# A change to a kernel

A Trainium2 kernel in raw Bass. Each change is traced through the code before it is run; then its result is given, and at the end why.

## The inputs

From the reference program:

~~~python
kernel_name = 'mk_flamingo_gated_d1_seqx_r8_a998d9'
~~~

The reference program's inputs, by name, type and shape:

~~~text
x: float32 [4, 256, 256]
ctx_1024: float32 [4, 256, 128]
g_xattn: float32 [1]
g_ffn: float32 [1]
L0_xattn_in_proj_w: float32 [256, 128]
L0_xattn_conv_w: float32 [256, 4]
L0_xattn_conv_b: float32 [256]
L0_xattn_x_proj_w: float32 [40, 256]
L0_xattn_dt_proj_w: float32 [256, 8]
L0_xattn_dt_proj_b: float32 [256]
L0_xattn_A_log: float32 [256, 16]
L0_xattn_D: float32 [256]
L0_ffn_gate_w: float32 [256, 8]
L0_ffn_w0: float32 [8, 256, 512]
L0_ffn_w1: float32 [8, 256, 512]
L0_ffn_wo: float32 [8, 512, 256]
L0_ffn_decoder_segment_ids: int32 [4, 256]
L0_ffn_decoder_positions: int32 [4, 256]
~~~

## The kernel

This version passes the check below. Parts that the changes do not touch are left out, as marked.

~~~python
from contextlib import ExitStack
import numpy as np
import concourse.bass as bass
from concourse import mybir
F32 = mybir.dt.float32
F32R = mybir.dt.float32r
I32 = mybir.dt.int32
U32 = mybir.dt.uint32
ALU = mybir.AluOpType
ACT = mybir.ActivationFunctionType
AX_X = mybir.AxisListType.X
P = 128
B, L, DX = 4, 256, 256
DM, DI, DS, DC, DR = 128, 256, 16, 4, 8
E, MH, TOPK = 8, 512, 2
TOK = B * L
NBLK = TOK // P
NQ = 2
QB = B // NQ
QT = QB * L
QBLK = QT // P
NT = NQ * DS * 2
SLOTS = (TOK * TOPK - E) // P + E
# ... lines 24 to 34 stand in the diff
EARLY = len(SPLIT_AT)
# ... lines 36 to 42 stand in the diff
C_RING = 4
def build(nc, x, ctx_1024, g_xattn, g_ffn, in_proj_w, conv_w, conv_b, x_proj_w, dt_proj_w, dt_proj_b,
          A_log, D, gate_w, w0, w1, wo, out):
    stack = ExitStack()
    with stack:
        def sb(name, shape, dt=F32):
            return stack.enter_context(nc.sbuf_tensor(name, shape, dt))
# ... lines 50 to 54 left out
        WO = sb("WO", [P, E, 4, DX])
# ... lines 56 to 61 left out
        ctx_sb = early_part(NBLK * DM).rearrange("p (t d) -> p t d", t=NBLK)
        ctxT = early_part(B * (L + DC - 1)).rearrange("p (b l) -> p b l", b=B)
        tapw = early_part(2 * DC * DM).rearrange("p (h k d) -> p h k d", h=2, k=DC)
        tapwT = early_part(2 * DC * P).rearrange("p (h k e) -> p h k e", h=2, k=DC)
        sp_relu, sp_ln, sp_rest = ([early_part(QT) for h in range(2)] for _ in range(3))
# ... lines 67 to 82 left out
        at_dA = nc.sbuf_base
        dA = sb("dA", [P, 2, QT])
        at_states = nc.sbuf_base
        states = sb("states", [P, RING, QT])
        at_hC = nc.sbuf_base
# ... lines 88 to 96 left out
        ones = sb("ones", [P, P])
        scaled_id = sb("scaled_id", [P, P])
        before = sb("before", [P, P])
# ... lines 100 to 107 left out
        tg = sb("tg", [P, 2])
        stats = sb("stats", [P, 2, NBLK, 6])
        mv = sb("mv", [P, 2, NBLK, 2])
        vare = sb("vare", [P, 2, NBLK])
        std = sb("std", [P, 2, NBLK])
        rstd = sb("rstd", [P, 2, NBLK])
        nmr = sb("nmr", [P, NBLK])
        eps_col = sb("eps_col", [P, 1])
        gate_sb = sb("gate_sb", [P, 2, E])
        lg = sb("lg", [P, QT])
        xproj_sb = lg[0:DR + 2 * DS, 0:DX]
        diag_D = lg[:, DX:2 * DX].rearrange("p (h e) -> p h e", h=2)
        ended = lg[:, 0:SLOTS * E].rearrange("p (s e) -> p s e", e=E)
        gc, gc_gz = sb("gc", [P, 2, E]), sb("gc_gz", [P, 2, E])
        base = sb("base", [P, NBLK, E])
# ... lines 123 to 158 stand in the diff
        hid = dA
# ... lines 160 to 169 stand in the diff
        WO_hi, WO_lo = ([overlay(f"{n}{i}", [P, 4, DX], at + b * 4 * DX * 4) for i, at in enumerate((at_u, at_xs))]
                        for n, b in (("WO_hi", 0), ("WO_lo", 1)))
        xT_hi, xT_lo = ([t[:, i, :, :] for i in range(2)] for t in (xT_hi_t, xT_lo_t))
        W0_hi, W1_hi = overlay("W0_hi", [P, E, 2, MH], at_W0_hi), overlay("W1_hi", [P, E, 2, MH], at_W1_hi)
        W0_lo, W1_lo = overlay("W0_lo", [P, E, 2, MH], at_W), overlay("W1_lo", [P, E, 2, MH], at_W + E * 2 * MH * 4)
        y_tile = [lg[:, i * DX:(i + 1) * DX] for i in range(2)]
# ... lines 176 to 178 left out
        PY = stack.enter_context(nc.psum_tensor("PY", [P, 2, QT], F32))
# ... lines 180 to 191 left out
        LOGITS, RANKS = ((bank[7], bank[7]), (bank[0], bank[1])), bank[2]
        COUNT = bank[5]
        TABLE = bank[3]
        x_rows = nc.dram_tensor("x_rows", [TOK, DX], F32, kind="Internal").ap()
        ld = {n: sem("ld_" + n) for n in ("ctx", "inw", "convw", "small", "cols", "gate", "A", "x0", "x1", "gates", "w0", "w1", "wo")}
        consts = sem("consts")
# ... lines 198 to 209 left out
        exp_done, dbu_done, scan_done, hc_done, y_done = map(sem, ("exp_done", "dbu_done", "scan_done", "hc_done", "y_done"))
        row_i_ok = sem("row_i_ok")
        x_stored, row_hot_ok, slot_id_ok, table_ps, y_at_ok, x_at_ok = map(
            sem, ("x_stored", "row_hot_ok", "slot_id_ok", "table_ps", "y_at_ok", "x_at_ok"))
        x2_ok, stats2_ok, ln_var2, rstd2_ok, nmr2_ok, xn_ok, logit_ps = map(
            sem, ("x2_ok", "stats2_ok", "ln_var2", "rstd2_ok", "nmr2_ok", "xn_ok", "logit_ps"))
        gc_ok, xT_turned, xT_kept, base_ps, base_kept = map(
            sem, ("gc_ok", "xT_turned", "xT_kept", "base_ps", "base_kept"))
        route, mask_ok, rank_ps, egap_ok, slots_ok = map(
            sem, ("route", "mask_ok", "rank_ps", "egap_ok", "slots_ok"))
# ... lines 220 to 223 left out
        nmr2_pool, mean_neg = sem("nmr2_pool"), sem("mean_neg")
# ... lines 225 to 233 left out
        slot_hot_ok, wts_ok, slot_w_ok, w_at_ps, w_at_ok = map(sem, ("slot_hot_ok", "wts_ok", "slot_w_ok", "w_at_ps", "w_at_ok"))
# ... lines 235 to 246 left out
        def _(sp):
            sp.dma_start(ctx_sb.rearrange("p (b r) d -> p b r d", r=2), ctx_1024.rearrange("b (p r) d -> p b r d", p=P)).then_inc(ld["ctx"], 16)
            sp.dma_start(inw, in_proj_w.rearrange("(p h) d -> p h d", p=P)).then_inc(ld["inw"], 16)
            for q in range(NQ):
                sp.dma_start(xs[:, q * QBLK:(q + 1) * QBLK, :].rearrange("p (b r) d -> p b r d", r=2),
                             x[q * QB:(q + 1) * QB].rearrange("b (p r) d -> p b r d", p=P)).then_inc(ld[f"x{q}"], 16)
            sp.dma_start(gate_sb[:, :, :], gate_w.rearrange("(p k) e -> p k e", p=P)).then_inc(ld["gate"], 16)
            sp.dma_start(Aneg[:, :, :], A_log.rearrange("(p h) n -> p h n", p=P)).then_inc(ld["A"], 16)
            for i, gv in enumerate((g_xattn, g_ffn)):
                sp.dma_start(gates[:, i:i + 1], gv.rearrange("(a n) -> a n", a=1).to_broadcast((P, 1))).then_inc(ld["gates"], 16)
            sp.wait_ge(ld["small"], 16 * 2)
            sp.wait_ge(ld["cols"], 16 * 3)
            sp.wait_ge(ld["gate"], 16)
            sp.wait_ge(ld["x1"], 16)
            for e in range(E):
                sp.dma_start(W1[:, e, :, :], w1[e].rearrange("(k p) m -> p k m", p=P)).then_inc(ld["w1"], 16)
            for e in range(E):
                sp.dma_start(W0[:, e, :, :], w0[e].rearrange("(k p) m -> p k m", p=P)).then_inc(ld["w0"], 16)
            def store_rows(q):
                sp.wait_ge(xn_ok, QBLK * (q + 1))
                sp.dma_start(x_rows[q * QT:(q + 1) * QT, :].rearrange("(b p r) d -> p b r d", p=P, r=2),
                             xn[:, q * QBLK:(q + 1) * QBLK, :].rearrange("p (b r) d -> p b r d", r=2)).then_inc(x_stored, 16)
            def store_pair(b):
                sp.wait_ge(xn_ok, 2 * b + 2)
                sp.dma_start(x_rows[b * L:(b + 1) * L, :].rearrange("(p r) d -> p r d", r=2), xn[:, 2 * b:2 * b + 2, :]).then_inc(x_stored, 16)
            def store_x2(q):
                sp.wait_ge(x2_ok, QB + q)
                if q:
                    sp.wait_ge(x2_dve, 1)
                sp.dma_start(out[q * QT:(q + 1) * QT, :].rearrange("(b p r) d -> p b r d", p=P, r=2),
                             xs[:, q * QBLK:(q + 1) * QBLK, :].rearrange("p (b r) d -> p b r d", r=2)).then_inc(stored, 16)
            def load_WO(n):
# ... lines 279 to 297 stand in the diff
        def _(pool):
            pool.memset(ident[:, :], 0.0).then_inc(consts, 1)
            pool.wait_ge(consts, 1)
            pool.affine_select(out=ident[:, :], in_=ident[:, :], compare_op=ALU.not_equal, fill=1.0, base=0,
                               pattern=[[-1, P]], channel_multiplier=1).then_inc(consts, 1)
            pool.memset(BC[:, :, :].bitcast(F32), 0.0).then_inc(consts, 1)
            pool.wait_ge(consts, 2)
            pool.tensor_tensor(sel[:, :], ident[:, BC_HI:BC_HI + 2 * DS], ident[:, BC_LO:BC_LO + 2 * DS], ALU.add).then_inc(sel_ok, 1)
            pool.memset(ones[:, :], 1.0).then_inc(consts, 1)
            pool.memset(before[:, :], 0.0).then_inc(consts, 1)
            pool.memset(carry[:, :, :], 1.0).then_inc(consts, 1)
            pool.wait_ge(consts, 6)
# ... lines 310 to 324 stand in the diff
            pool.memset(iota_k[:, :, 0:1], -1.0).then_inc(consts, 1)
            pool.memset(eps_col[:, :], EPS).then_inc(eps_ok, 1)
            pool.memset(neg_id[:, :], 0.0).then_inc(neg_ok, 1)
            pool.wait_ge(neg_ok, 1)
            pool.affine_select(out=neg_id[:, :], in_=neg_id[:, :], compare_op=ALU.not_equal, fill=-1.0, base=0,
                               pattern=[[-1, P]], channel_multiplier=1).then_inc(neg_ok, 1)
            pool.wait_ge(ld["cols"], 16 * 3)
            pool.wait_ge(small_ok, 3)
            for h in range(2):
                pool.tensor_scalar(diag_D[:, h, :], ident[:, :], cols[:, 2, h:h + 1], None, ALU.mult).then_inc(diag_ok, 1)
            pool.wait_ge(relu_act, 1)
            pool.wait_ge(rest_ok, 2)
            pool.tensor_tensor(sp_relu[1], sp_relu[1], sp_rest[1], ALU.subtract).then_inc(base_pool, 1)
            def drive_input(c):
                pool.wait_ge(delta_copied, c - 1)
                pool.wait_ge(u_ok, 2 * NQ)
                pool.tensor_tensor(du[c], delta[c], u[:, c // 2, c % 2, :], ALU.mult).then_inc(du_pool, 1)
            def lower(i):
                pool.wait_ge(W_hi_ok, i + 1)
                pool.tensor_tensor(lo_part(i), whole_part(i), hi_part(i), ALU.subtract).then_inc(W_lo_pool, 1)
            def times_C(at, end):
                for n in range(at, end):
# ... lines 347 to 351 left out
                    pool.tensor_tensor(hC[:, n % 2, :], states[:, n % RING, :], C_rep[:, pair % C_RING, :], ALU.mult).then_inc(hc_done, 1)
                    if n in SPLIT_AT:
                        lower(SPLIT_AT.index(n))
                    if n == MEAN_AT:
                        pool.wait_ge(rstd2_ok, 1)
                        pool.tensor_tensor(nmr[:, 0:QBLK], mv[:, 1, 0:QBLK, 0], rstd[:, 1, 0:QBLK], ALU.mult).then_inc(mean_neg, 1)
                        pool.wait_ge(mean_neg, 1)
                        pool.tensor_scalar(nmr[:, 0:QBLK], nmr[:, 0:QBLK], -1.0, None, ALU.mult).then_inc(nmr2_pool, 1)
# ... lines 360 to 375 left out
            for s in range(SLOTS):
# ... lines 377 to 381 left out
                pool.indirect_dma_start(out=out, out_offset=bass.IndirectOffsetOnAxis(ap=y_at[:, s:s + 1], axis=0),
                                        in_=y_tile[s % 2], in_offset=None, compute_op=ALU.add).then_inc(y_out[s % 2], 16)
        @block.scalar
        def _(act):
# ... lines 386 to 393 left out
            act.wait_ge(ctxT_ps, 2 * QB * NQ)
            act.wait_ge(ctxT_ok, 1)
            act.activation(ctxT[:, QB:, DC - 1:].rearrange("p b (l r) -> p b r l", r=2),
                           bank[5].rearrange("p (b r l) -> p b r l", b=QB, r=2), ACT.Copy).then_inc(ctxT_act, 1)
# ... lines 398 to 416 left out
            act.wait_ge(ld["gates"], 32)
            act.activation(tg[:, :], gates[:, :], ACT.Tanh).then_inc(tanh_ok, 1)
            act.wait_ge(dt_w_made, 1)
            act.activation(dt_w.rearrange("p h e -> p (h e)"), dt_w_ps, ACT.Copy).then_inc(dt_w_ok, 1)
            for h in range(2):
# ... lines 422 to 428 stand in the diff
            def x2_out(b):
                act.wait_ge(x2_ps, b + 1)
                act.activation(xs[:, 2 * b:2 * b + 2, :].rearrange("p t d -> p (t d)"), PZ[b % QB][:, :], ACT.Copy).then_inc(x2_ok, 1)
            def delta_out(c):
                act.wait_ge(delta_ps, c - 1)
# ... lines 434 to 439 left out
            def base_out(q):
                act.wait_ge(base_ps, q + 1)
                act.activation(base[:, q * QBLK:(q + 1) * QBLK, :].rearrange("p t e -> p (t e)"), PZ[0][:, 0:QBLK * E], ACT.Copy).then_inc(base_kept, 1)
# ... lines 443 to 485 left out
            def rows_hi(q):
                act.wait_ge(xd_ps, q + 1)
                act.wait_ge(consts, 3)
                act.activation(BC[0:BC_LO + 2 * DS, q, :], XD[q], ACT.Copy).then_inc(bc_hi, 1)
            def spread_C(pair):
                act.wait_ge(c_ps, pair + 1)
                if pair >= C_RING:
                    act.wait_ge(hc_done, 2 * (pair - C_RING + 1))
                act.activation(C_rep[:, pair % C_RING, :], BCR[(pair + 1) % 2], ACT.Copy).then_inc(c_ok, 1)
            def decay(at, end):
                for n in range(at, end):
                    q, pair, h = n // (2 * DS), n // 2, n % 2
                    for i in range(2 * NQ):
                        if n == X_OUT_AT[i]:
                            x_out(i // 2, i % 2)
                    if n == BASE_OUT_AT:
                        base_out(0)
                    if n in DELTA_AT:
                        delta_out(2 + DELTA_AT.index(n))
                    if n == ROOT_AT:
                        root(0)
                    if n in X2_OUT_AT:
                        x2_out(X2_OUT_AT.index(n))
                    if n in SPLIT_AT:
                        if n == SPLIT_AT[0]:
                            act.wait_ge(ld["w1"], 16 * E)
                        if SPLITS[SPLIT_AT.index(n)] == (0, 0, 0):
                            act.wait_ge(ld["w0"], 16 * E)
                            act.wait_ge(delta_copied, 2)
                            act.wait_ge(one_plus, 2 * NQ)
# ... lines 516 to 521 stand in the diff
                    if n >= 2:
                        act.wait_ge(scan_done, n - 1)
                    act.activation(DEC[n % 2].rearrange("p (b l) -> p b l", b=QB)[:, :, 1:L],
                                   delta[2 * q + h].rearrange("p (b l) -> p b l", b=QB)[:, :, 1:L],
                                   ACT.Exp, scale=Aneg[:, h, pair % DS:pair % DS + 1]).then_inc(exp_done, 1)
                    if n == 0:
# ... lines 528 to 560 left out
            positive(3)
            decay(9, 10)
            magnitude(3)
            decay(10, 12)
            exponent(3)
            plus_one(3)
# ... lines 567 to 581 stand in the diff
            for i in range(EARLY + 9, len(SPLITS)):
                upper(i)
            root(1)
            normed(range(QBLK, NBLK))
            act.wait_ge(gap_ok, 1)
            act.activation(egap[:, :], gap[:, :], ACT.Exp).then_inc(egap_ok, 1)
            act.preload_act_table_set("silu_and_others")
            act.wait_ge(ld["wo"], 16 * E)
            act.wait_ge(x_stored, 16 * (NQ + 1))
            act.wait_ge(stored, 16 * NQ)
            def xT_out(s, i):
# ... lines 593 to 595 left out
                act.activation(xT_hi[i].rearrange("p k t -> p (k t)"), bank[6][:, i * DX:(i + 1) * DX], ACT.Copy).then_inc(xT_ok, 1)
# ... lines 597 to 646 left out
        def _(pe):
            pe.wait_ge(consts, 2)
# ... lines 649 to 700 left out
            pe.wait_ge(consts, 4)
# ... lines 702 to 706 left out
            def spread_B(pair):
# ... lines 708 to 710 left out
                pe.matmul(BCR[pair % 2], sel[:, pair % DS:pair % DS + 1].to_broadcast((P, P)), BC[:, pair // DS, :], start=True, stop=True).then_inc(b_ps, 1)
            def spread_C(pair):
                pe.wait_ge(bc_lo, pair // DS + 1)
                if pair:
                    pe.wait_ge(dbu_done, 2 * pair)
                pe.matmul(BCR[(pair + 1) % 2], sel[:, DS + pair % DS:DS + pair % DS + 1].to_broadcast((P, P)), BC[:, pair // DS, :], start=True, stop=True).then_inc(c_ps, 1)
# ... lines 717 to 777 left out
            def router(q, h):
                pe.wait_ge(gc_ok, 3)
                pe.wait_ge(gz_ok, 2 * q + h + 1)
                if not q:
                    pe.wait_ge(x2_ok, QB)
                for r in range(QBLK):
                    at = h * 64 + r * E
# ... lines 785 to 787 left out
            def ranks():
                pe.wait_ge(mask_ok, 1)
                pe.matmul(RANKS[:, 0:E * NBLK], before[:, :], mask[:, :, :].rearrange("p e t -> p (e t)"), start=True, stop=False)
                pe.wait_ge(mask_sum, 1)
                pe.matmul(COUNT[:, 0:E], ones[:, :], upto[:, :, NBLK - 1], start=True, stop=True).then_inc(count_ps, 1)
                pe.matmul(RANKS[:, 0:E * NBLK], ones[:, :], upto[:, :, :].rearrange("p e t -> p (e t)"), start=False, stop=True).then_inc(rank_ps, 1)
            pe.wait_ge(sel_ok, 1)
            pe.wait_ge(consts, 7)
# ... lines 796 to 810 left out
            at = RAW_AT
            for c in (2, 3):
                for part in range(3):
                    through(at, SUM_AT[c - 2][part] + 1)
                    delta_sum(c, part)
                    at = SUM_AT[c - 2][part] + 1
# ... lines 817 to 836 left out
            through(ROUTER_AT[1] + 1, TURN_X_AT[3] + 1)
            turn_x(1, 1)
            at = TURN_X_AT[3] + 1
            for r in range(QBLK):
                through(at, BASE_AT[1 + r // 2] + 1)
                base_logits(1, r)
                at = BASE_AT[1 + r // 2] + 1
            through(at, ADD_NEXT_AT + 1)
            add_x(1, 1)
            through(ADD_NEXT_AT + 1, NT)
            def fill(place, to):
                for _ in range(FILL[place]):
                    pe.matmul(to, W1_hi[:, 0, 0, 0:P], W1_hi[:, 0, 0, :], start=True, stop=True)
            def gated_rows(r, h):
                pe.wait_ge(gz_ok, 2 + h + 1)
                x2 = PZ[r][:, :].rearrange("p (l e h) -> p l h e", l=2, h=2)
                for l in range(2):
                    mm = pe.matmul(x2[:, l, h, :], z_cols[:, QBLK + 2 * r + h, l, :], scaled_id[:, :],
                                   start=(r == 0), stop=(r == 0 or (h == 1 and l == 1)))
                if h:
                    mm.then_inc(x2_ps, 1)
            pe.wait_ge(scan_done, NT)
# ... lines 859 to 878 stand in the diff
                        fill("rows", PD[1][:, :])
                    pe.wait_ge(row_hot_ok, j // 4 + 1)
                mm = pe.matmul(TABLE[:, 0:COLS], row_hot[:, j, :], slot_id[:, j, :], start=(j == 0), stop=(j == n - 1))
            mm.then_inc(table_ps, 1)
            fill("weights", PD[1][:, :])
            pe.wait_ge(slot_w_ok, 2)
            for j in range(n):
                if j and j % 4 == 0:
                    fill("table", PD[1][:, :])
                mm = pe.matmul(bank[5][:, 0:2 * COLS].rearrange("p (i s) -> p i s", i=2), row_hot[:, j, :], slot_w[:, :, j, :], start=(j == 0), stop=(j == n - 1))
            mm.then_inc(w_at_ps, 1)
            def x_turn(s, i, loaded):
# ... lines 891 to 893 left out
                for k in range(2):
                    mm = pe.transpose(bank[6][:, i * DX + k * P:i * DX + (k + 1) * P], x_tile[i][:, k * P:(k + 1) * P], ident[:, :])
                mm.then_inc(xT_ps, 1)
            def product(hi, lo, dest, i, expert, done, split=None):
                terms = [(x, w, k) for x, w in ((xT_hi, hi), (xT_hi, lo), (xT_lo, hi)) for k in range(2)]
                for n, (x, w, k) in enumerate(terms):
# ... lines 900 to 956 left out
            pe.wait_ge(W_lo_pool, EARLY)
            pe.wait_ge(W_hi_ok, len(SPLITS))
# ... lines 959 to 980 left out
        def _(dve):
# ... lines 982 to 984 left out
            for k in range(DC):
                dve.tensor_scalar(tapw[:, 1, k, :], inw[:, 1, :], convw[:, 1, k:k + 1], None, ALU.mult).then_inc(tapw_ok, 1)
            dve.wait_ge(ctxT_ps, 2 * QB)
            dve.tensor_copy(ctxT[:, 0:QB, DC - 1:].rearrange("p b (l r) -> p b r l", r=2),
                            bank[4].rearrange("p (b r l) -> p b r l", b=QB, r=2)).then_inc(ctxT_ok, 1)
            dve.memset(xprojT[:, :, 0:BC_HI], 0.0).then_inc(small_ok, 1)
            def first_stats(q):
                base = q * (2 * QBLK + 1)
# ... lines 993 to 996 left out
                dve.wait_ge(stats_ok, base + QBLK)
                for i in range(q * QBLK, (q + 1) * QBLK):
                    dve.bn_aggr(mv[:, 0, i, :], stats[:, 0, i, :]).then_inc(stats_ok, 1)
                dve.wait_ge(stats_ok, base + 2 * QBLK)
                dve.tensor_scalar(vare[:, 0, cut], mv[:, 0, cut, 1], EPS, None, ALU.add).then_inc(stats_ok, 1)
            def first_mean(q):
                cut = slice(q * QBLK, (q + 1) * QBLK)
                dve.wait_ge(rstd_ok, q + 1)
                dve.scalar_tensor_tensor(out=nmr[:, cut], in0=mv[:, 0, cut, 0], scalar=-1.0, in1=rstd[:, 0, cut],
                                         op0=ALU.mult, op1=ALU.mult).then_inc(nmr_ok, 1)
# ... lines 1007 to 1020 left out
            def centred_gate():
                dve.wait_ge(smallT_ps, 2)
                dve.wait_ge(consts, 2)
                dve.scalar_tensor_tensor(out=gc[:, :, :], in0=gate_sum.rearrange("p (o e) -> p o e", o=1).to_broadcast((P, 2, E)), scalar=-1.0 / DX,
                                         in1=gate_sb[:, :, :], op0=ALU.mult, op1=ALU.add).then_inc(gc_ok, 1)
                dve.wait_ge(gc_ok, 1)
                dve.wait_ge(tanh_ok, 1)
                dve.tensor_scalar(gc_gz[:, :, :], gc[:, :, :], tg[:, 0:1], None, ALU.mult).then_inc(gc_ok, 1)
                dve.tensor_scalar(scaled_id[:, :], ident[:, :], tg[:, 0:1], None, ALU.mult).then_inc(gc_ok, 1)
            def rows_lo(q):
                dve.wait_ge(bc_hi, q + 1)
                rows = slice(BC_LO, BC_LO + 2 * DS)
                dve.tensor_tensor(BC[rows, q, :], XD[q][rows, :], BC[rows, q, :], ALU.subtract).then_inc(bc_lo, 1)
            def magnitude(c):
                dve.wait_ge(relu_ok, c + 1)
                dve.scalar_tensor_tensor(out=sp_exp[c], in0=sp_relu[c], scalar=-2.0, in1=DRAW[c], op0=ALU.mult, op1=ALU.add).then_inc(abs_ok, 1)
            def relu(c):
                dve.wait_ge(draw_ps, c + 1)
                dve.wait_ge(ld["cols"], 16 * 3)
                dve.tensor_scalar(sp_relu[c], DRAW[c], cols[:, 1, c % 2:c % 2 + 1], 0.0, ALU.add, ALU.max).then_inc(relu_ok, 1)
            def rounding(c):
                if c < 2:
                    dve.wait_ge(sp_exp_ok, c + 1)
                    dve.tensor_scalar(sp_rest[c], sp_exp[c], 1.0, None, ALU.add).then_inc(one_plus, 1)
                dve.wait_ge(one_plus, c + 1)
                dve.scalar_tensor_tensor(out=sp_rest[c], in0=sp_rest[c] if c < 2 else DRAW[c], scalar=1.0, in1=sp_exp[c],
                                         op0=ALU.subtract, op1=ALU.subtract).then_inc(rest_ok, 1)
            def delta_sum(c):
# ... lines 1049 to 1053 left out
                dve.tensor_tensor(delta[c], sp_relu[c], sp_ln[c], ALU.add).then_inc(delta_ok, 1)
            def drive_input(c):
                dve.wait_ge(delta_ok, c + 1)
                dve.tensor_tensor(du[c], delta[c], u[:, c // 2, c % 2, :], ALU.mult).then_inc(du_ok, 1)
# ... lines 1058 to 1061 left out
            for i in range(2):
                dve.memset(DEC[i].rearrange("p (b l) -> p b l", b=QB)[:, :, 0:1], 0.0).then_inc(dec_clear, 1)
            rounding(0)
            dve.wait_ge(rest_ok, 1)
            dve.tensor_tensor(sp_relu[0], sp_relu[0], sp_rest[0], ALU.subtract).then_inc(base_ok, 1)
# ... lines 1067 to 1069 left out
            dve.tensor_scalar(Aneg[:, :, :], Aneg[:, :, :], -1.0, None, ALU.mult).then_inc(Aneg_ok, 1)
            drive_input(0)
            rounding(1)
            def drive(n):
# ... lines 1074 to 1076 left out
                if n >= RING:
                    dve.wait_ge(hc_done, n - RING + 1)
                dve.tensor_tensor(states[:, n % RING, :], BCR[pair % 2], du[2 * q + h], ALU.mult).then_inc(dbu_done, 1)
            def scan(n):
                dve.wait_ge(exp_done, n + 1)
                dve.wait_ge(dbu_done, n + 1)
                dve.tensor_tensor_scan(states[:, n % RING, :], DEC[n % 2], states[:, n % RING, :], 0.0,
                                       ALU.mult, ALU.add).then_inc(scan_done, 1)
# ... lines 1085 to 1089 left out
            def gated(q, h):
                it = 2 * q + h
                dve.wait_ge(y_done, NT // NQ * q + 2 * DS - 1 + h)
                dve.wait_ge(zs_ok, QBLK * q + QB * (h + 1) if q else QBLK)
# ... lines 1094 to 1096 left out
                dve.tensor_tensor(zh, PY[:, h, :].rearrange("p (r l) -> p r l", r=QB), zh, ALU.mult).then_inc(gz_ok, 1)
            def row_stat(i):
                if i // 2 == QB:
                    dve.wait_ge(x2_dve, 1)
                else:
                    dve.wait_ge(x2_ok, i // 2 + 1 if i < QBLK else QB + 1)
                dve.bn_stats(stats[:, 1, i, :], xs[:, i, :]).then_inc(stats2_ok, 1)
            def residual():
                dve.wait_ge(x2_ps, QB + 1)
                rows = xs[:, QBLK:QBLK + 2, :].rearrange("p t d -> p (t d)")
                dve.tensor_tensor(rows, PZ[0][:, :], rows, ALU.add).then_inc(x2_dve, 1)
# ... lines 1108 to 1110 left out
            def variance(q):
                base = q * 2 * QBLK
                dve.wait_ge(stats2_ok, base + QBLK)
                for i in range(q * QBLK, (q + 1) * QBLK):
                    dve.bn_aggr(mv[:, 1, i, :], stats[:, 1, i, :]).then_inc(stats2_ok, 1)
            def normed(q):
                cut = slice(q * QBLK, (q + 1) * QBLK)
                dve.wait_ge(rstd2_ok, NQ)
                dve.scalar_tensor_tensor(out=nmr[:, cut], in0=mv[:, 1, cut, 0], scalar=-1.0, in1=rstd[:, 1, cut],
                                         op0=ALU.mult, op1=ALU.mult).then_inc(nmr2_ok, 1)
            steps = [0]
            def link(ins):
                ins.then_inc(route, 1)
                steps[0] += 1
                dve.wait_ge(route, steps[0])
            def mark(ins):
                ins.then_inc(route, 1)
                steps[0] += 1
                return steps[0]
            def need(step):
                dve.wait_ge(route, step)
            def logits_of(q):
                cut = slice(q * QBLK, (q + 1) * QBLK)
                dve.wait_ge(base_kept, q + 1)
                for h in range(2):
# ... lines 1136 to 1138 left out
                    dve.tensor_tensor(logits[:, cut, :].rearrange("p t e -> p (t e)"), LOGITS[q][h][:, h * 64:h * 64 + QBLK * E],
                                      (logits if h else base)[:, cut, :].rearrange("p t e -> p (t e)"), ALU.add).then_inc(logits_ok, 1)
            def best_two(q):
                dve.wait_ge(logits_ok, 2 * q + 2)
                for r in range(q * QBLK, (q + 1) * QBLK):
                    found = mark(dve.max(top[:, r, :], logits[:, r, :]))
                need(found)
                for r in range(q * QBLK, (q + 1) * QBLK):
# ... lines 1147 to 1158 stand in the diff
            def lower(parts):
                for i in parts:
# ... lines 1161 to 1213 stand in the diff
            scan(0)
            delta_sum(1)
            drive_input(1)
            drive(1)
            through(1, LOW_AT)
            rows_lo(1)
            first_mean(1)
            through(LOW_AT, 8)
# ... lines 1222 to 1225 left out
            gated(0, 0)
            through(GATE_AT[0], GATE_AT[1])
            gated(0, 1)
            at = GATE_AT[1]
            for i in range(QBLK):
                through(at, STATS_AT[i])
                row_stat(i)
                at = STATS_AT[i]
            through(at, STATS_AT[QBLK])
            variance(0)
            through(STATS_AT[QBLK], LOGITS_AT)
            logits_of(0)
            through(LOGITS_AT, NT)
            dve.wait_ge(c_ok, NT // 2)
            dve.wait_ge(y_done, NT - 2)
            dve.wait_ge(scan_done, NT)
            dve.tensor_tensor(hC[:, 1, :], states[:, (NT - 1) % RING, :], C_rep[:, (NT // 2 - 1) % C_RING, :], ALU.mult).then_inc(last_hc, 1)
            best_two(0)
            gated(1, 0)
            gated(1, 1)
            logits_of(1)
            chosen_two(best_two(1))
            link(dve.tensor_tensor(gap[:, :], top[:, :, 1], top[:, :, 0], ALU.subtract))
            residual()
            row_stats(1, 0)
            places()
# ... lines 1252 to 1274 stand in the diff
            expert = mark(dve.tensor_scalar(slot_f[:, :], slot_f[:, :], float(E - 1), None, ALU.min))
            need(expert)
            dve.tensor_copy(slot_tab[:, :], slot_f[:, :]).then_inc(slots_ok, 1)
            dve.scalar_tensor_tensor(out=y_at[:, :], in0=TABLE[:, 0:COLS], scalar=-1.0, in1=spare[:, :],
                                     op0=ALU.add, op1=ALU.add).then_inc(y_at_ok, 1)
            def split_x(s, i):
                dve.wait_ge(xT_ok, s + 1)
                dve.tensor_tensor(xT_lo[i].rearrange("p k t -> p (k t)"), bank[6][:, i * DX:(i + 1) * DX],
                                  xT_hi[i].rearrange("p k t -> p (k t)"), ALU.subtract).then_inc(xT_split, 1)
            def hidden(s, i):
                dve.wait_ge(silu_ok, s + 1)
                dve.wait_ge(u_ps, s + 1)
                dve.tensor_tensor(hid[:, i, :], bank[2 + i][:, :], hid[:, i, :], ALU.mult).then_inc(hid_ok, 1)
            def split_hidT(s, i):
                dve.wait_ge(hidT_ok, s + 1)
                dve.tensor_tensor(hidT_lo[:, :, :].rearrange("p k t -> p (k t)"), bank[4 + i],
                                  hidT_hi[:, :, :].rearrange("p k t -> p (k t)"), ALU.subtract).then_inc(hidT_split, 1)
            def split_WO(s, i):
                expert = dve.value_load(slot_tab[0:1, bass.ds(s, 1)], min_val=0, max_val=E - 1)
                for h in range(2):
                    cut = slice(2 * h, 2 * h + 2)
                    dve.wait_ge(WO_ok, 2 * s + h + 1)
                    dve.tensor_tensor(WO_lo[i][:, cut, :].rearrange("p k n -> p (k n)"),
                                      WO[:, bass.ds(expert, 1), cut, :].rearrange("p o k n -> p (o k n)"),
                                      WO_hi[i][:, cut, :].rearrange("p k n -> p (k n)"), ALU.subtract).then_inc(WO_split, 1)
            split_x(0, 0)
            dve.wait_ge(w_at_ps, 1)
            dve.tensor_copy(w_at[:, :], bank[5][:, 0:COLS]).then_inc(w_at_ok, 1)
            dve.wait_ge(w_at_ok, 1)
            dve.tensor_tensor(w_at[:, :], w_at[:, :], bank[5][:, COLS:2 * COLS], ALU.add).then_inc(w_at_ok, 1)
# ... lines 1305 to 1343 left out
~~~

## The check

Each version is built for the chip and then run in the instruction-level simulator with its race detector on. The run must end, and the outputs must be finite and agree with the reference within bounds. A version can fail by a data race, a semaphore race, a deadlock, NaN or inf, wrong values, a read of memory that it has not written, or a refusal by the build. The simulator fills memory that was never written with NaN and refuses most reads of bytes that still belong to an earlier tile.

## Change 1, to the kernel above

~~~diff
--- before.py
+++ after.py
@@ -24,11 +24,12 @@
 EPS = 1e-5
 GATE_AT = (34, 35)
 SUM_AT, DELTA_AT, DU_AT = ((11, 13, 15), (17, 18, 19)), (20, 24), (22, 29)
-TURN_X_AT, X_OUT_AT, BASE_AT, BASE_OUT_AT = (25, 25, 46, 54), (30, 30, 51, 59), (31, 60, 61), 36
+TURN_X_AT, X_OUT_AT, BASE_AT, BASE_OUT_AT = (25, 25, 46, 53), (30, 30, 51, 58), (31, 59, 60), 36
 ADD_X_AT, ADD_GZ_AT, X2_OUT_AT = (37, 38), (39, 40), (44, 45)
-ROUTER_AT, LOGITS_AT, STATS_AT, MEAN_AT = (47, 48), 53, (46, 47, 48, 49, 51), 57
-ADD_NEXT_AT = 62
-RAW_AT, LOW_AT, ROOT_AT = 4, 3, 54
+ROUTER_AT, LOGITS_AT, STATS_AT, MEAN_AT = (47, 48), 52, (46, 47, 48, 49, 51), 55
+ADD_NEXT_AT = 61
+NORMED_AT = (59, 61, 62, 63)
+RAW_AT, LOW_AT, ROOT_AT = 4, 3, 53
 UNROLL = 6
 SPLITS = tuple((w, e, k) for w, experts in ((1, range(6)), (0, range(E)), (1, range(6, E))) for e in experts for k in range(2))
 SPLIT_AT = (3, 6, 9, 12, 15, 18, 24, 26, 31, 33, 36, 39, 41, 44, 47, 49, 52, 54)
@@ -36,7 +37,7 @@
 UPPER_AT = (50, 53, 56, 57, 59, 60, 62)
 LATE = tuple(range(EARLY, EARLY + 8)) + (28, 29, 26, 27, 30, 31)
 GATE_LOW, UP_LOW = {3: 2, 4: 4, 5: 6, 6: 8, 7: 12}, {6: 10, 7: 14}
-FILL = {"gated": 3, "mask": 3, "places": 17, "rows": 1, "weights": 6, "table": 1, "turn": 3}
+FILL = {"placing": 10, "placed": 8, "rows": 1, "weights": 6, "table": 1, "turn": 3}
 COLS = SLOTS + SLOTS % 2
 BC_HI, BC_LO = 32, 64
 RING = 4
@@ -123,36 +124,36 @@
         logits = sb("logits", [P, NBLK, E])
         top = sb("top", [P, NBLK, 8])
         topi = sb("topi", [P, NBLK, 8], U32)
-        iota_e = sb("iota_e", [P, QBLK, E])
-        result_id = sb("result_id", [P, NQ, TOPK, QBLK])
+        iota_e = sb("iota_e", [P, NBLK, E])
+        result_id = sb("result_id", [P, TOPK, NBLK])
         iota_row = sb("iota_row", [P, P])
         spare_id = sb("spare_id", [P, 1])
-        hot = sb("hot", [P, NQ, TOPK, QBLK, E])
+        hot = sb("hot", [P, TOPK, NBLK, E])
         mask = sb("mask", [P, E, NBLK])
         rank = sb("rank", [P, NBLK, E])
         carry = sb("carry", [P, E, NBLK])
         upto = sb("upto", [P, E, NBLK])
         iota_k = sb("iota_k", [P, E, NBLK])
         over = sb("over", [P, E, NBLK])
-        tiles = sb("tiles", [P, E])
-        tile_end = sb("tile_end", [P, E])
-        first_slot = sb("first_slot", [P, E])
+        tiles = sb("tiles", [P, 1 + E])
+        tile_ends = sb("tile_ends", [P, 1 + E])
+        first_slot, tile_end = tile_ends[:, 0:E], tile_ends[:, 1:1 + E]
         iota_s = sb("iota_s", [P, SLOTS, E])
         iota_c = sb("iota_c", [P, 1, COLS])
         slot_f = sb("slot_f", [P, SLOTS])
         slot_tab = sb("slot_tab", [P, SLOTS], I32)
-        picked = sb("picked", [P, NQ, TOPK, QBLK, E])
-        rank_f = sb("rank_f", [P, NQ, TOPK, QBLK])
-        rank_i = sb("rank_i", [P, NQ, TOPK, QBLK], U32)
-        row_i = sb("row_i", [P, NQ, TOPK, QBLK], U32)
-        tile_i = sb("tile_i", [P, NQ, TOPK, QBLK], U32)
+        picked = sb("picked", [P, TOPK, NBLK, E])
+        rank_f = sb("rank_f", [P, TOPK * NBLK])
+        rank_i = sb("rank_i", [P, TOPK * NBLK], U32)
+        row_i = sb("row_i", [P, TOPK * NBLK], U32)
+        tile_i = sb("tile_i", [P, TOPK * NBLK], U32)
         spare = sb("spare", [P, COLS])
         y_at = sb("y_at", [P, COLS], U32)
         x_at = sb("x_at", [P, COLS], U32)
         gap = sb("gap", [P, NBLK])
         egap = sb("egap", [P, NBLK])
         eden = sb("eden", [P, NBLK])
-        wts = sb("wts", [P, NQ, TOPK, QBLK])
+        wts = sb("wts", [P, TOPK, NBLK])
         w_at = sb("w_at", [P, COLS])
         sp_exp = [dA[:, h, :] for h in range(2)] + [tapwT[:, h, :, :].rearrange("p k e -> p (k e)") for h in range(2)]
         delta, du = ([t[:, q, h, :] for q in range(NQ) for h in range(2)] for t in (delta_sb, du_sb))
@@ -160,10 +161,10 @@
         def overlay(name, shape, offset):
             return nc.alloc_sbuf_tensor_at(name, shape, F32R, offset=offset)
         x_tile = [hC[:, 0, i * DX:(i + 1) * DX] for i in range(2)]
-        row_hot = overlay("row_hot", [P, NQ * TOPK * QBLK, P], at_states)
-        slot_w = overlay("slot_w", [P, 2, NQ * TOPK * QBLK, COLS], at_dA)
-        w_hi, w_lo = (overlay(name, [P, NQ * TOPK * QBLK], at_dA + (6 + i) * 512) for i, name in enumerate(("w_hi", "w_lo")))
-        slot_id = overlay("slot_id", [P, NQ * TOPK * QBLK, COLS], at_hC + 2 * DX * 4)
+        row_hot = overlay("row_hot", [P, TOPK * NBLK, P], at_states)
+        slot_w = overlay("slot_w", [P, 2, TOPK * NBLK, COLS], at_dA)
+        w_hi, w_lo = (overlay(name, [P, TOPK * NBLK], at_dA + (6 + i) * 512) for i, name in enumerate(("w_hi", "w_lo")))
+        slot_id = overlay("slot_id", [P, TOPK * NBLK, COLS], at_hC + 2 * DX * 4)
         xT_hi_t = overlay("xT_hi", [P, 2, 2, P], at_states + QT * 4)
         xT_lo_t = overlay("xT_lo", [P, 2, 2, P], at_states)
         hidT_hi, hidT_lo = (overlay(n, [P, 4, P], at_states + b * QT * 4) for n, b in (("hidT_hi", 2), ("hidT_lo", 3)))
@@ -279,19 +280,18 @@
                 for e in range(2 * n, 2 * n + 2):
                     sp.dma_start(WO[:, e, :, :], wo[e].rearrange("(k p) n -> p k n", p=P)).then_inc(ld["wo"], 16)
             store_x2(0)
-            sp.wait_ge(hc_done, NT - 1)
+            sp.wait_ge(dbu_done, NT)
             sp.wait_ge(exp_done, NT)
-            sp.wait_ge(dbu_done, NT)
+            store_rows(0)
             load_WO(0)
             load_WO(1)
             sp.wait_ge(last_hc, 1)
             load_WO(3)
-            store_rows(0)
             sp.wait_ge(x2_ps, NQ * QB)
             load_WO(2)
+            store_x2(1)
             store_pair(2)
             store_pair(3)
-            store_x2(1)
             for i in range(2):
                 sp.wait_ge(y_out[i], 16 * ((SLOTS + 1 - i) // 2))
         @block.gpsimd
@@ -310,15 +310,15 @@
             pool.affine_select(out=before[:, :], in_=before[:, :], compare_op=ALU.is_gt, fill=-1.0, base=0,
                                pattern=[[1, P]], channel_multiplier=-1).then_inc(consts, 1)
             pool.memset(carry[:, :, 0:1], 0.0).then_inc(consts, 1)
-            for tab, pattern in ((iota_e, [[0, QBLK], [1, E]]), (iota_c, [[0, 1], [1, COLS]]), (iota_k, [[0, E], [P, NBLK]]),
+            for tab, pattern in ((iota_e, [[0, NBLK], [1, E]]), (iota_c, [[0, 1], [1, COLS]]), (iota_k, [[0, E], [P, NBLK]]),
                                  (iota_s, [[1, SLOTS], [0, E]])):
                 pool.iota(tab[:, :, :], pattern=pattern, base=0, channel_multiplier=0,
                           allow_small_or_imprecise_dtypes=True).then_inc(consts, 1)
             pool.iota(iota_row[:, :], pattern=[[1, P]], base=0, channel_multiplier=0,
                       allow_small_or_imprecise_dtypes=True).then_inc(consts, 1)
-            for q in range(NQ):
-                pool.iota(result_id[:, q, :, :].rearrange("p k (b r) -> p k b r", r=2), pattern=[[0, TOPK], [L, QB], [1, 2]], base=q * QT + 1,
-                          channel_multiplier=2, allow_small_or_imprecise_dtypes=True).then_inc(consts, 1)
+            pool.iota(result_id[:, :, :].rearrange("p k (b r) -> p k b r", r=2), pattern=[[0, TOPK], [L, B], [1, 2]], base=1,
+                      channel_multiplier=2, allow_small_or_imprecise_dtypes=True).then_inc(consts, 1)
+            pool.memset(tiles[:, 0:1], 0.0).then_inc(consts, 1)
             pool.iota(spare_id[:, :], pattern=[[0, 1]], base=TOK + 1, channel_multiplier=1,
                       allow_small_or_imprecise_dtypes=True).then_inc(consts, 1)
             pool.wait_ge(consts, 11)
@@ -422,7 +422,7 @@
                 src = xprojT_ps[h][:, DR:DR + 2 * DS].rearrange("p (o n) -> p o n", o=1).to_broadcast((P, 2, 2 * DS))
                 act.activation(xprojT[:, h, BC_HI:].rearrange("p (r n) -> p r n", r=2), src, ACT.Copy).then_inc(small_ok, 1)
             def normed(blocks):
-                act.wait_ge(nmr2_ok if blocks[0] else nmr2_pool, 1)
+                act.wait_ge(nmr2_ok if blocks[0] >= QBLK else nmr2_pool, 1)
                 for i in blocks:
                     act.activation(xn[:, i, :], xs[:, i, :], ACT.Identity, bias=nmr[:, i:i + 1],
                                    scale=rstd[:, 1, i:i + 1]).then_inc(xn_ok, 1)
@@ -516,6 +516,8 @@
                         upper(SPLIT_AT.index(n))
                     if n in UPPER_AT:
                         upper(EARLY + UPPER_AT.index(n))
+                    if n in NORMED_AT:
+                        normed((NORMED_AT.index(n),))
                     if h == 0 and pair:
                         spread_C(pair)
                     act.wait_ge(delta_copied if q else delta_ok, h + 1)
@@ -567,15 +569,14 @@
             decay(12, 16)
             logarithm(3)
             decay(16, NT)
-            base_out(1)
             act.wait_ge(exp_done, NT)
             act.preload_act_table_set("silu_and_others")
             for i in (QBLK, QBLK + 2, QBLK + 1, QBLK + 3):
                 silu_z(i)
+            base_out(1)
             act.preload_act_table_set("natural_log_exp_and_others")
             act.wait_ge(b_ps, NT // 2)
             act.wait_ge(c_ps, NT // 2)
-            normed(range(QBLK))
             for i in range(EARLY + len(UPPER_AT), EARLY + 9):
                 upper(i)
             x2_out(3)
@@ -859,20 +860,20 @@
             pe.wait_ge(W_hi_ok, 1)
             pe.wait_ge(dbu_done, NT)
             pe.wait_ge(c_ok, NT // 2)
-            fill("gated", TABLE)
             router(1, 0)
             pe.wait_ge(base_kept, 2)
             gated_rows(0, 0)
             router(1, 1)
+            gated_rows(0, 1)
             gated_rows(1, 0)
-            gated_rows(0, 1)
             gated_rows(1, 1)
-            fill("mask", TABLE)
             ranks()
-            fill("places", TABLE)
+            fill("placing", TABLE)
+            pe.wait_ge(slot_hot_ok, 1)
+            fill("placed", TABLE)
             pe.wait_ge(slot_id_ok, 1)
             pe.wait_ge(logits_ok, 2 * NQ)
-            n = NQ * TOPK * QBLK
+            n = TOPK * NBLK
             for j in range(n):
                 if j % 4 == 0:
                     if j:
@@ -1147,12 +1148,12 @@
                     found = mark(dve.max_index(topi[:, r, :], top[:, r, :], logits[:, r, :]))
                 return found
             def chosen_two(found):
-                which = iota_e[:, :, :].rearrange("p (o t) e -> p o t e", o=1).to_broadcast((P, NQ, QBLK, E))
+                which = iota_e[:, :, :].rearrange("p (o t) e -> p o t e", o=1).to_broadcast((P, TOPK, NBLK, E))
+                at = topi[:, :, 0:TOPK].rearrange("p t (k o) -> p k t o", o=1).to_broadcast((P, TOPK, NBLK, E))
                 need(found)
-                for k in range(TOPK):
-                    chosen = mark(dve.tensor_tensor(hot[:, :, k, :, :], which, topi[:, :, k:k + 1].rearrange("p (q t) o -> p q t o", q=NQ).to_broadcast((P, NQ, QBLK, E)), ALU.is_equal))
+                chosen = mark(dve.tensor_tensor(hot[:, :, :, :], which, at, ALU.is_equal))
                 need(chosen)
-                dve.tensor_tensor(mask[:, :, :].rearrange("p e (q t) -> p q t e", q=NQ), hot[:, :, 0, :, :], hot[:, :, 1, :, :], ALU.add).then_inc(mask_ok, 1)
+                dve.tensor_tensor(mask[:, :, :].rearrange("p e t -> p t e"), hot[:, 0, :, :], hot[:, 1, :, :], ALU.add).then_inc(mask_ok, 1)
                 dve.wait_ge(mask_ok, 1)
                 dve.tensor_tensor_scan(upto[:, :, :].rearrange("p e t -> p (e t)"), carry[:, :, :].rearrange("p e t -> p (e t)"),
                                        mask[:, :, :].rearrange("p e t -> p (e t)"), 0.0, ALU.mult, ALU.add).then_inc(mask_sum, 1)
@@ -1161,53 +1162,50 @@
                     dve.wait_ge(W_hi_ok, i + 1)
                     dve.tensor_tensor(lo_part(i), whole_part(i), hi_part(i), ALU.subtract).then_inc(W_lo_dve, 1)
             def rows_hot(j):
-                rf = row_i[:, :, :, :].rearrange("p q k t -> p (q k t)")[:, 4 * j:4 * j + 4].rearrange("p (n o) -> p n o", o=1).to_broadcast((P, 4, P))
+                rf = row_i[:, 4 * j:4 * j + 4].rearrange("p (n o) -> p n o", o=1).to_broadcast((P, 4, P))
                 ri = iota_row[:, :].rearrange("p (o r) -> p o r", o=1).to_broadcast((P, 4, P))
                 dve.wait_ge(row_i_ok, 1)
                 dve.tensor_tensor(row_hot[:, 4 * j:4 * j + 4, :], ri, rf, ALU.is_equal).then_inc(row_hot_ok, 1)
             def places():
-                n = NQ * TOPK * QBLK
+                n = TOPK * NBLK
                 dve.wait_ge(count_ps, 1)
                 dve.wait_ge(consts, 17)
                 count = COUNT[:, 0:E].rearrange("p (e o) -> p e o", o=1).to_broadcast((P, E, NBLK))
                 exceeded = mark(dve.tensor_tensor(over[:, :, :], count, iota_k[:, :, :], ALU.is_gt))
                 row_stat(6)
                 need(exceeded)
-                tiled = mark(dve.tensor_reduce(tiles[:, :], over[:, :, :], AX_X, ALU.add))
+                tiled = mark(dve.tensor_reduce(tiles[:, 1:1 + E], over[:, :, :], AX_X, ALU.add))
                 row_stat(7)
                 need(tiled)
-                ends = mark(dve.tensor_tensor_scan(tile_end[:, :], ones[:, 0:E], tiles[:, :], 0.0, ALU.mult, ALU.add))
+                ends = mark(dve.tensor_tensor_scan(tile_ends[:, :], ones[:, 0:1 + E], tiles[:, :], 0.0, ALU.mult, ALU.add))
                 dve.wait_ge(stats2_ok, 3 * QBLK)
                 dve.bn_aggr(mv[:, 1, 4, :], stats[:, 1, 4, :]).then_inc(stats2_ok, 1)
                 need(ends)
-                starts = mark(dve.tensor_tensor(first_slot[:, :], tile_end[:, :], tiles[:, :], ALU.subtract))
+                dve.wait_ge(rank_ps, 1)
+                placed = mark(dve.scalar_tensor_tensor(out=rank[:, :, :].rearrange("p t e -> p e t"), in0=first_slot.rearrange("p (e o) -> p e o", o=1).to_broadcast((P, E, NBLK)),
+                                                       scalar=float(P), in1=RANKS[:, 0:E * NBLK].rearrange("p (e t) -> p e t", e=E), op0=ALU.mult, op1=ALU.add))
                 dve.bn_aggr(mv[:, 1, 5, :], stats[:, 1, 5, :]).then_inc(stats2_ok, 1)
-                need(starts)
-                dve.wait_ge(rank_ps, 1)
-                placed = mark(dve.scalar_tensor_tensor(out=rank[:, :, :].rearrange("p t e -> p e t"), in0=first_slot[:, :].rearrange("p (e o) -> p e o", o=1).to_broadcast((P, E, NBLK)),
-                                                       scalar=float(P), in1=RANKS[:, 0:E * NBLK].rearrange("p (e t) -> p e t", e=E), op0=ALU.mult, op1=ALU.add))
+                need(placed)
+                chosen = mark(dve.tensor_tensor(picked[:, :, :, :].rearrange("p k t e -> p k (t e)"), hot[:, :, :, :].rearrange("p k t e -> p k (t e)"),
+                                                rank[:, :, :].rearrange("p (o t) e -> p o (t e)", o=1).to_broadcast((P, TOPK, NBLK * E)), ALU.mult))
                 dve.bn_aggr(mv[:, 1, 6, :], stats[:, 1, 6, :]).then_inc(stats2_ok, 1)
-                need(placed)
-                at_all = rank[:, :, :].rearrange("p (q t) e -> p q (t e)", q=NQ)
-                for k in range(TOPK):
-                    chosen = mark(dve.tensor_tensor(picked[:, :, k, :, :].rearrange("p q t e -> p q (t e)"), hot[:, :, k, :, :].rearrange("p q t e -> p q (t e)"), at_all, ALU.mult))
+                need(chosen)
+                summed = mark(dve.tensor_reduce(rank_f[:, :], picked[:, :, :, :].rearrange("p k t e -> p (k t) e"), AX_X, ALU.add))
                 dve.bn_aggr(mv[:, 1, 7, :], stats[:, 1, 7, :]).then_inc(stats2_ok, 1)
-                need(chosen)
-                summed = mark(dve.tensor_reduce(rank_f[:, :, :, :].rearrange("p q k t -> p (q k t)"), picked[:, :, :, :, :].rearrange("p q k t e -> p (q k t) e"), AX_X, ALU.add))
                 need(summed)
-                whole = mark(dve.tensor_copy(rank_i[:, :, :, :], rank_f[:, :, :, :]))
+                whole = mark(dve.tensor_copy(rank_i[:, :], rank_f[:, :]))
                 need(whole)
-                dve.tensor_scalar(row_i[:, :, :, :], rank_i[:, :, :, :], P - 1, None, ALU.bitwise_and).then_inc(row_i_ok, 1)
-                slots = mark(dve.tensor_scalar(tile_i[:, :, :, :], rank_i[:, :, :, :], P.bit_length() - 1, None, ALU.logical_shift_right))
+                dve.tensor_scalar(row_i[:, :], rank_i[:, :], P - 1, None, ALU.bitwise_and).then_inc(row_i_ok, 1)
+                slots = mark(dve.tensor_scalar(tile_i[:, :], rank_i[:, :], P.bit_length() - 1, None, ALU.logical_shift_right))
                 need(slots)
                 wide = lambda t: t.rearrange("p (n o) -> p n o", o=1).to_broadcast((P, n, COLS))
-                dve.tensor_tensor(slot_w[:, 0, :, :], iota_c[:, :, :].to_broadcast((P, n, COLS)), wide(tile_i[:, :, :, :].rearrange("p q k t -> p (q k t)")), ALU.is_equal).then_inc(slot_hot_ok, 1)
+                dve.tensor_tensor(slot_w[:, 0, :, :], iota_c[:, :, :].to_broadcast((P, n, COLS)), wide(tile_i[:, :]), ALU.is_equal).then_inc(slot_hot_ok, 1)
                 normed(1)
                 dve.wait_ge(rstd2_ok, NQ)
                 dve.tensor_tensor(gap[:, :], gap[:, :], rstd[:, 1, :], ALU.mult).then_inc(gap_ok, 1)
                 rows_hot(0)
                 dve.wait_ge(slot_hot_ok, 1)
-                dve.tensor_tensor(slot_id[:, :, :], slot_w[:, 0, :, :].bitcast(F32), wide(result_id[:, :, :, :].rearrange("p q k t -> p (q k t)")), ALU.mult).then_inc(slot_id_ok, 1)
+                dve.tensor_tensor(slot_id[:, :, :], slot_w[:, 0, :, :].bitcast(F32), wide(result_id[:, :, :].rearrange("p k t -> p (k t)")), ALU.mult).then_inc(slot_id_ok, 1)
                 for j in range(1, 4):
                     rows_hot(j)
             drive(0)
@@ -1252,23 +1250,22 @@
             dve.wait_ge(egap_ok, 1)
             link(dve.tensor_scalar(eden[:, :], egap[:, :], 1.0, None, ALU.add))
             link(dve.reciprocal(eden[:, :], eden[:, :]))
-            by_q = lambda t: t[:, :].rearrange("p (q t) -> p q t", q=NQ)
-            link(dve.tensor_scalar(wts[:, :, 0, :], by_q(eden), tg[:, 1:2], None, ALU.mult))
-            link(dve.tensor_tensor(wts[:, :, 1, :], wts[:, :, 0, :], by_q(egap), ALU.mult))
+            link(dve.tensor_scalar(wts[:, 0, :], eden[:, :], tg[:, 1:2], None, ALU.mult))
+            link(dve.tensor_tensor(wts[:, 1, :], wts[:, 0, :], egap[:, :], ALU.mult))
             dve.wait_ge(table_ps, 1)
             dve.tensor_scalar(x_at[:, :], TABLE[:, 0:COLS], -1.0, 0.0, ALU.add, ALU.max).then_inc(x_at_ok, 1)
-            of_wts = wts[:, :, :, :].rearrange("p q k t -> p (q k t)")
+            of_wts = wts[:, :, :].rearrange("p k t -> p (k t)")
             dve.tensor_copy(w_hi[:, :], of_wts).then_inc(w_hi_ok, 1)
             dve.wait_ge(w_hi_ok, 1)
             dve.tensor_tensor(w_lo[:, :], of_wts, w_hi[:, :], ALU.subtract).then_inc(w_lo_ok, 1)
-            wide_w = lambda t: t[:, :].bitcast(F32).rearrange("p (n o) -> p n o", o=1).to_broadcast((P, NQ * TOPK * QBLK, COLS))
+            wide_w = lambda t: t[:, :].bitcast(F32).rearrange("p (n o) -> p n o", o=1).to_broadcast((P, TOPK * NBLK, COLS))
             hot_w = slot_w[:, 0, :, :].bitcast(F32)
             dve.wait_ge(w_lo_ok, 1)
             dve.tensor_tensor(slot_w[:, 1, :, :], hot_w, wide_w(w_lo), ALU.mult).then_inc(slot_w_ok, 1)
             dve.wait_ge(slot_w_ok, 1)
             dve.tensor_tensor(slot_w[:, 0, :, :], hot_w, wide_w(w_hi), ALU.mult).then_inc(slot_w_ok, 1)
             link(dve.tensor_tensor(ended[:, :, :], iota_s[:, :, :],
-                                   tile_end[:, :].rearrange("p (o e) -> p o e", o=1).to_broadcast((P, SLOTS, E)), ALU.is_ge))
+                                   tile_end.rearrange("p (o e) -> p o e", o=1).to_broadcast((P, SLOTS, E)), ALU.is_ge))
             expert = mark(dve.tensor_reduce(slot_f[:, :], ended[:, :, :], AX_X, ALU.add))
             empty = mark(dve.tensor_scalar(spare[:, :], TABLE[:, 0:COLS], 0.0, spare_id[:, 0:1], ALU.is_equal, ALU.mult))
             need(expert)
~~~

### Trace

1. Hunks in order.
 - Schedule constants: TURN_X, X_OUT, BASE, LOGITS, MEAN, ADD_NEXT and ROOT move earlier; NORMED_AT is new.
 - FILL keys: "placing" and "placed" replace "gated", "mask" and "places".
 - Routing tables are re-laid from (q,k,t) to (k,t); `tiles` becomes [P,9], and `tile_ends` [P,9] holds two views.
 - Overlays keep their 16-entry size under new names.
 - SP: `sp.wait_ge(hc_done, NT - 1)` goes, store_rows(0) moves up, and store_x2(1) moves ahead of the pairs.
 - Pool: iota_e is wider, there is one result_id iota, and a memset of tiles column 0 is added.
 - ACT: the test in normed changes, normed runs inside decay, and base_out(1) moves after the silus.
 - PE: gated_rows is reordered, the fills move, and a wait on slot_hot_ok is added.
 - DVE: chosen_two, places and the weights follow the new layout.

2. Does every consts threshold still hold? Increments: ident 2, BC 3, ones 4, before 5, carry 6, affine 7, carry column 8, iota_e 9, iota_c 10, iota_k 11, iota_s 12, iota_row 13, result_id 14, tiles 15, spare_id 16, iota_k column 17. The former count was also 17, with two result_id iotas and no tiles memset. `pool.wait_ge(consts, 11)` still covers iota_k before its column is rewritten. `dve.wait_ge(consts, 17)` covers tiles[:,0:1] before the scan. No NaN arises there.

3. Are the slots the same? The scan runs over 9 columns with ones as multiplier: tile_ends[0]=0, tile_ends[e+1]= sum of tiles through e. first_slot = columns 0..7 is the exclusive sum, and tile_end = columns 1..8 the inclusive one. `need(ends)` precedes the first read of first_slot, and rank_ps is waited there too. The removed subtract has no other reader. `ended` takes the tile_end view of shape [P,8], which is right.

4. Layout. In `hot`, iota_e has free shape (2,8,8) with steps 0,8,1, and topi has steps 1 (k), 8 (t), 0: equality per (k,t,e). mask through "p e t -> p t e" adds hot[:,0] and hot[:,1], each [P,8,8]. picked multiplies [P,2,64] by rank broadcast over k, and the reduce gives 16 values in (k t) order. result_id is 1+256b+2p+r for t=2b+r, the former token number. wts[:,0,:] and wts[:,1,:] flatten as (k t) as well. row_hot, slot_id, slot_w and w_hi all index the same n=16. slot_w takes 2*16*24*4=3072 bytes, ending at w_hi's offset 6*512. Values agree.

5. normed in decay: n=59 → block 0, 61 → 1, 62 → 2, 63 → 3. With the old test, blocks 1..3 would have waited on nmr2_ok; `blocks[0] >= QBLK` sends them to nmr2_pool. That semaphore comes from Pool after hC of n=55, which needs rstd2_ok 1 from root(0) at ACT n=53. root(0) rests on variance(0), issued on DVE after scan step 50. ACT 59 therefore waits for work that needs nothing past exp 55: no cycle. rstd is ordered through rstd2_ok → Pool → nmr2_pool. xs blocks 0..3 come from x2_out at 44 and 45, through the stats chain. The placement of xn is left out, so whether another live tensor shares its bytes at n=59 cannot be settled here.

6. ACT tail: base_out(1) now follows four silu_z. PE needs base_kept 2 only after router(1,0), and router(1,0) needs gz_ok 3, for which DVE waits zs_ok 4+2=6. ACT reaches base_out without PE's tail, since base_logits(1,·) at 59 and 60 come earlier on PE. Order holds, and PZ[0] is read before gated_rows(0,0) overwrites it.

7. PE tail: x2_ps rises on gated_rows(0,1), then on (1,1). The residual wait `x2_ps, QB + 1` = 3 is met by (0,1), so the reorder only advances it. Among the gated_rows, PZ[0] then has no further PE writer; (1,0) and (1,1) write PZ[1]. PE's slot_hot_ok 1 depends on count_ps and rank_ps, both already issued. No cycle, and TABLE's j=0 matmul starts afresh.

8. SP order: store_rows(0) waits xn_ok 4, given at ACT n=63; earlier waits dbu_done 64 and exp_done 64 do not depend on it. store_x2(1) waits x2_ok 3 and x2_dve 1, neither of which needs store_pair. No hang.

9. The lost wait. What did `sp.wait_ge(hc_done, NT - 1)` protect? NT=64, and the printed hC multiply for the last index, n=63, is on DVE with last_hc. That leaves Pool n=0..62, matching hc_done 63. Each Pool instruction reads states and `C_rep[:, pair % C_RING, :]`; n=62 reads pair 31, slot 3. On SP, the two waits hc_done 63 and last_hc together covered every reader of C_rep before load_WO(3).

10. Does last_hc alone imply Pool n=62? Before that multiply DVE waits `c_ok, NT // 2`, `y_done, NT - 2` and `scan_done, NT`. From gated, y_done for the first q is 31 at h=0 and 32 at h=1, so y_done is n+1; 62 means n ≤ 61. That proves hC through 61 and leaves 62 out. drive(63) waits hc_done 63-4+1=60. spread_C(31) waits hc_done 2*(31-4+1)=56. xn_ok 4 comes from ACT n=63 and adds nothing about Pool 62. So Pool n=62 is unordered with last_hc; it may start at scan_done 63 while DVE runs scan 63 and the last multiply.

11. Are WO's bytes those of C_rep? A WO pair is 2*4*256*4=8192 bytes. delta and du are each 2*2*512*4=8192, C_rep is 4*512*4=8192, and z_cols, as indexed, is also 8192. The gates on the four pairs match the last readers of four such tensors: exp_done 64 for delta, dbu_done 64 for du, last_hc for C_rep, x2_ps 4 for z_cols. The declaring lines are left out, so the overlap is inferred. No other tensor in print that last_hc finishes reading would need that gate: states has its own allocation, and scans would need only scan_done.

12. Under that placement load_WO(3) writes C_rep slot 3 with no order after Pool's read at n=62. The Trainium skill's architecture page says engines run in parallel and synchronize only through semaphores, so Pool's queue gives SP's DMA no order. The later x2_ps wait stands after load_WO(3), too late.

13. Weighing: layout, counts and waits elsewhere close. The fault expected first is the DMA of WO pair 3 against Pool's last read of C_rep, reported as a data race. The reservation is the unseen declaration of C_rep; a lesser one is xn's placement.

Verdict before the run: it fails with a data race (chance of passing: 36 in 100).

### Result

The version failed with a data race.

~~~text
RaceCondition: Single-core race (core 0)
WRITE(WO) without proper synchronization with prior op READ(WO) which is Pool instruction #114, but this WRITE is only synchronized with Pool instructions through #113. The current op is SDMA packets on HWDGE queue of SP (qSPDynamicHW) engines 0,1,2,3,4,5,6,7,8,9,10,11,12,13,14,15 (#31 on engine 0).
Prior Instruction I-458 :  PL TensorTensor wait:S[y_done]>=61 out=[dt.float32@hC_set:[[1024, 128], [1, 512]]] in=[dt.float32@states_set+1024:[[2048, 128], [1, 512]], dt.float32@WO_set+7680:[[8192, 128], [1, 512]]] op=AluOpType.mult  update:S[hc_done]++1
Current Instruction I-109 :  SP DMACopy out=[dt.float32@WO_set+7168:[[8192, 128], [256, 4], [1, 256]]] in=[dt.float32@in_L0_ffn_wo_set+917504:[[256, 128], [32768, 4], [1, 256]]] queue=qSPDynamicHW mode=Copy oob_is_err=True cce_op=AluOpType.bypass single_packet=False ant_dge_precooked=True  update:S[ld_wo]+=16
~~~

## Trying a fix

Steps 9 to 12 found it: Pool #114 is `n=62`, reading `C_rep` slot 3 at WO+7680. I-109 writes expert 7 from WO+7168, ordered only through #113. `load_WO(3)` needs `hc_done` 63 besides `last_hc`; the earlier position, ahead of `load_WO(0)`, is not needed.

~~~diff
--- before.py
+++ after.py
@@ -286,4 +286,5 @@
             load_WO(0)
             load_WO(1)
+            sp.wait_ge(hc_done, NT - 1)
             sp.wait_ge(last_hc, 1)
             load_WO(3)
~~~

Pool raises `hc_done` to 63 only after `n=62` has read `C_rep`, and DVE's `last_hc` covers `n=63`, so both readers precede `load_WO(3)`. Pool's last multiply waits for `y_done` 61 and nothing from SP's later loads, so no cycle arises. `store_rows(0)` keeps its early place. The remaining risk is a second fault in the reordered tail, where several lines are left out. Chance of passing: 85 in 100.

The patched version passed the check.

The run confirms the restored `hc_done` wait; the patched version was not run on a chip. The patch cures the fault and gives up only the overlap of `load_WO(3)`, and SP's work after it, with Pool's last multiply. Raising `dve.wait_ge(y_done, NT - 2)` by one would likely order the read too, by left-out PE lines. The reordered tail passed without being tested alone. That Pool's last multiply waits for none of SP's later loads rests partly on the left-out lines 347 to 351; the patched run ended, so no cycle arose in it.

## Why change 1 failed

A wait for a count does not prove work that comes after what the count covers. `dve.wait_ge(y_done, NT - 2)` proves Pool's multiplies through n=61, so `last_hc` carries no more than that to SP. Before the change, `sp.wait_ge(hc_done, NT - 1)` stood ahead of `load_WO(0)`, and SP's order extended it to `load_WO(3)`.

A chip could give wrong values: the Trainium skill's architecture page says engines synchronize only through semaphores, so the DMA may overwrite C values while Pool reads them.

The trace in hindsight. The verdict before the run was right, and steps 9, 10 and 12 decided it. Step 1 says that the overlays take new names; they keep their names, and only their shapes are spelled with other constants. Step 11 inferred the overlay of C_rep on WO from sizes, with the declaring lines left out; the message's two operands on `WO_set` settle it. Step 5 left the placement of xn at n=59 open: the patched version keeps `NORMED_AT` as the change set it and passes, so no such fault showed in the check.

To carry over. When a DMA wait that guards reused SBUF is removed, check that the waits left cover the last read or write of those bytes on each engine; here the other engine's final multiply followed y_done 62, one read short of Pool's n=62.
